# A change to a kernel

A Trainium2 kernel in raw Bass. Each change is traced through the code before it is run; then its result is given, and at the end why.

## The inputs

From the reference program:

~~~python
kernel_name = 'mk_xattn_ffn_d4_seqx_r4_6c7928'
~~~

The reference program's inputs, by name, type and shape:

~~~text
x: float32 [8, 256, 256]
ctx_1024: float32 [8, 77, 256]
fside_BxSxS2_0: float32 [8, 256, 77]
mask_BxS2_ik0: int32 [8, 77]
mask_BxS2_if0: int32 [8, 77]
L0_xattn_w_q: float32 [256, 256]
L0_xattn_b_q: float32 [256]
L0_xattn_w_k: float32 [256, 256]
L0_xattn_b_k: float32 [256]
L0_xattn_w_v: float32 [256, 256]
L0_xattn_b_v: float32 [256]
L0_xattn_w_o: float32 [256, 256]
L0_xattn_b_o: float32 [256]
L0_ffn_W_r: float32 [256, 256]
L0_ffn_W_k: float32 [256, 256]
L0_ffn_W_v: float32 [256, 256]
L0_ffn_mu_r: float32 [256]
L0_ffn_mu_k: float32 [256]
L1_ffn_w_router: float32 [8, 256]
L1_ffn_w1: float32 [8, 256, 352]
L1_ffn_w2: float32 [8, 352, 256]
L1_ffn_w3: float32 [8, 256, 352]
L2_xattn_W: float32 [256, 256]
L2_xattn_b: float32 [256]
L2_ffn_gate_w: float32 [8, 256]
L2_ffn_shared_gate: float32 [512, 256]
L2_ffn_shared_up: float32 [512, 256]
L2_ffn_shared_down: float32 [256, 512]
L2_ffn_r_gate: float32 [8, 512, 256]
L2_ffn_r_up: float32 [8, 512, 256]
L2_ffn_r_down: float32 [8, 256, 512]
L3_xattn_Wq: float32 [256, 256]
L3_xattn_Wk: float32 [256, 256]
L3_xattn_Wv: float32 [256, 256]
L3_xattn_Wo: float32 [256, 256]
L3_ffn_weight_int8: int8 [256, 256]
L3_ffn_weight_scale: float32 [256, 1]
L3_ffn_bias: float32 [256]
~~~

## The kernel

This version passes the check below. Parts that the changes do not touch are left out, as marked.

~~~python
from contextlib import ExitStack
import numpy as np
import concourse.bass as bass
import concourse.mybir as mybir
F32 = mybir.dt.float32
BF16 = mybir.dt.bfloat16
I32 = mybir.dt.int32
I8 = mybir.dt.int8
U32 = mybir.dt.uint32
ALU = mybir.AluOpType
ACT = mybir.ActivationFunctionType
AX = mybir.AxisListType
P = 128
B, S, D = 8, 256, 256
SK = 77
DH = 16
G = D // P
HG = P // DH
T = S // P
NT = B * T
UNITS = G * T
E = 8
F1, F2 = 352, 512
EPS = 1e-5
NEG = -1e30
# ... lines 26 to 33 stand in the diff
    if not isinstance(count, int) or count > 0:
        engine.wait_ge(semaphore, count)
def software_pipeline(engine, body, slots, depth, warm, batches=B):
    total = batches * slots
    for s in range(warm * slots):
        body(s // slots, s % slots, lambda lag, s=s: lag <= s)
    with engine.Fori(warm, batches) as b:
        for j in range(slots):
# ... lines 42 to 47 stand in the diff
            return ctx.enter_context(nc.sbuf_tensor(name, shape, dt))
        def sem(name):
            return ctx.enter_context(nc.semaphore(name))
        X = sb("X", [P, NT, D])
        XT = sb("XT", [P, B, G, S + 1])
        ctxT = sb("ctxT", [P, G, B * SK])
        W = sb("W", [P, 4, G, D])
# ... lines 55 to 66 stand in the diff
        iota8 = sb("iota8", [P, E])
        LG = sb("LG", [P, NT, E])
# ... lines 69 to 72 left out
        MEANS = sb("MEANS", [P, NT])
        RSTDS = sb("RSTDS", [P, NT])
# ... lines 75 to 78 left out
        score = sb("score", [P, NT])
        gsum = sb("gsum", [P, NT])
# ... lines 81 to 96 stand in the diff
        BIAS = BIASf.rearrange("p (n k) -> p n k", n=NT)
        Z = BIASf.rearrange("p (u k) -> p u k", u=2)
# ... lines 99 to 105 stand in the diff
        mx, sm, rs = small[:, 0], small[:, 1], small[:, 2]
        tAf, tBf, xrf, xkf, kreluf, ksqf, rsigf, rvf = carve((G * S,) * 8)
        halves = lambda f: f.rearrange("p (g s) -> p g s", g=G)
        tA, tB, xrT, xkT, krelu, ksq = map(halves, (tAf, tBf, xrf, xkf, kreluf, ksqf))
        rsig, rv = halves(rsigf), halves(rvf)
# ... lines 111 to 114 left out
        XS = XSf.rearrange("p (u g s) -> p u g s", u=2, g=G)
        SL = SLf.rearrange("p (u f) -> p u f", u=2)
# ... lines 117 to 124 stand in the diff
        LTs = LTf[0:E]
        hot, picked = (f.rearrange("p (k t e) -> p k t e", k=2, e=E) for f in (hotf, pickedf))
# ... lines 127 to 134 left out
        WBF = WBf.bitcast(BF16)[:, 0:G * D].rearrange("p (g n) -> p g n", g=G)
        QI = QIf.bitcast(BF16)[:, 0:G * S].rearrange("p (g s) -> p g s", g=G)
# ... lines 137 to 152 stand in the diff
        lt_psum = sem("lt_psum"); lt_ready = sem("lt_ready"); lg_psum = sem("lg_psum"); lg_ready = sem("lg_ready")
        route_dve = sem("route_dve"); route_act = sem("route_act")
        xs_ready = sem("xs_ready"); h_psum = sem("h_psum"); silu_ready = sem("silu_ready"); hh_ready = sem("hh_ready")
        ht_psum = sem("ht_psum"); ht_ready = sem("ht_ready"); y_psum = sem("y_psum"); y_taken = sem("y_taken"); y_ready = sem("y_ready")
        rows_ready = sem("rows_ready"); scattered = [sem(f"scattered{i}") for i in range(4)]
        slots_zeroed = sem("slots_zeroed")
        rows_in = [sem(f"rows_in{i}") for i in range(2)]; rows_out = [sem(f"rows_out{i}") for i in range(2)]
        xt2_psum = sem("xt2_psum")
        gathered = [sem(f"gathered{i}") for i in range(4)]; gathered_used = sem("gathered_used"); tri_ready = sem("tri_ready")
        taken_ready = sem("taken_ready"); count_psum = sem("count_psum")
        qi_ready = sem("qi_ready"); f_psum = sem("f_psum"); f_taken = sem("f_taken")
# ... lines 164 to 168 left out
        NORM = dict(setup=0, a0=8, f0=16, m1=24, n4=32, a2=40, n6=48, a3=56)
        SUM = dict(a0=0, f0=8, m1=16, a2=24, a3=32)
        LAYER = dict(a0=0, a2=1, a3=2)
        TOPK = dict(e1=2, e2=1)
        SLOTS = {s: NT * k + E - 1 for s, k in TOPK.items()}
        FIRST = dict(e1=0, s2=SLOTS["e1"], e2=SLOTS["e1"] + NT)
        FIRST_X = dict(e1=0, e2=SLOTS["e1"])
        WIDTH = dict(e1=F1, s2=F2, e2=F2)
# ... lines 177 to 183 left out
        def moved(stage, q, pairs=0):
# ... lines 185 to 196 left out
        def hold(engine):
            engine.nop().then_inc(held, 1)
        def xt_of(b):
            return XT[:, bass.ds(b, 1), :, 1:S + 1].rearrange("p o g s -> p (o g) s")
        def x_of(b):
            return X[:, bass.ds(b * T, T), :]
        def repeat(ap, n):
            return ap.unsqueeze(1).to_broadcast([ap.shape[0], n, ap.shape[1]])
        def spread(ap, n):
            return ap.unsqueeze(2).to_broadcast([ap.shape[0], ap.shape[1], n])
        def l1_w(e, k):
            base = e * (2 * G * F1 + 3 * D) + k * G * F1
            return WE[:, base:base + G * F1].rearrange("p (g f) -> p g f", g=G)
        def l1_wd(e):
            base = e * (2 * G * F1 + 3 * D) + 2 * G * F1
            return WE[:, base:base + 3 * D].rearrange("p (c d) -> p c d", c=3)
        def l2_w(e, k):
            base = e * EW + k * G * F2
            return WE[:, base:base + G * F2].rearrange("p (g f) -> p g f", g=G)
        def l2_wd(e):
            base = e * EW + 2 * G * F2
            return WE[:, base:base + 4 * D].rearrange("p (c d) -> p c d", c=4)
        @block.sync
        def _(sp):
# ... lines 221 to 224 left out
            sp.dma_start(X[:, :, :], a["x"].rearrange("b (t p) d -> p (b t) d", p=P)).then_inc(x_loaded, 16)
# ... lines 226 to 231 left out
            everywhere(MASKI, "mask0", small_loaded)
# ... lines 233 to 240 stand in the diff
                for k, name in enumerate(("L1_w1", "L1_w3")):
# ... lines 242 to 244 left out
                sp.dma_start(l1_wd(e)[0:F1 - 2 * P, 2], w2[2 * P:F1]).then_inc(moe_loaded, 16)
# ... lines 246 to 248 left out
            sp.dma_start(V, a["ctx"].rearrange("b k d -> k b d")).then_inc(ctx_loaded, 16)
            sp.wait_ge(stage_done, 4 * ST["f0"])
            square(0, "L2_WT")
            sp.dma_start(WR[:, :, :], a["L1_wrT"].rearrange("(g p) n -> p g n", p=P)).then_inc(w_loaded, 16)
            def expert_tiles(stage):
                xs, ys = a[BUFS[stage][0]], a[BUFS[stage][1]]
                first = FIRST_X[stage]
                def body(i, live):
                    if live(0):
                        n, q = first + i[0], i[1]
                        after(sp, xt2_psum, n - 1)
                        sp.dma_start(XR[:, q], xs[bass.ds((n - first) * P, P)]).then_inc(rows_in[q], 16)
                    if live(4):
                        n, q = first + i[0] - 4, i[1]
                        sp.wait_ge(y_ready, n + 1)
                        sp.dma_start(ys[bass.ds((n - first) * P, P)], YO[:, q]).then_inc(rows_out[q], 16)
# ... lines 265 to 268 left out
            expert_tiles("e1")
# ... lines 270 to 289 left out
            expert_tiles("e2")
            sp.wait_ge(stage_done, 4 * ST["a3"])
# ... lines 292 to 295 left out
            with sp.Fori(0, B) as b:
                sp.wait_ge(x_final, b + 1)
                sp.dma_start(a["out"][bass.ds(b, 1)].rearrange("o (t p) d -> p (o t) d", p=P), x_of(b)).then_inc(stored, 16)
# ... lines 299 to 317 stand in the diff
                def block_diagonal_keys(b, g):
                    after(pool, s_psum, u0 + UNITS * b - 2 + 2 * g)
# ... lines 320 to 357 stand in the diff
            for e in range(E):
                pool.memset(iota8[:, e:e + 1], float(e))
            pool.drain()
            pool.affine_select(out=ident[:, :], in_=ident[:, :], compare_op=ALU.not_equal, fill=1.0, base=0,
                               pattern=[[-1, P]], channel_multiplier=1)
            pool.affine_select(out=headmask[:, :], in_=headmask[:, :], compare_op=ALU.is_ge, fill=0.0, base=0,
# ... lines 364 to 378 stand in the diff
            end_stage(pool, "a0")
            def ffn_body(b, j, live):
                if live(0):
                    after(pool, mixed, b)
                    for dst, k in ((tA, 4), (tB, 5)):
                        for g in range(G):
# ... lines 385 to 403 stand in the diff
                slots = a[BUFS[stage][0]]
                for t in range(NT):
                    pool.wait_ge(rows_ready, first + t + 1)
                    for k in range(TOPK[stage]):
                        pool.indirect_dma_start(slots[:, :], bass.IndirectOffsetOnAxis(ap=slot_u[:, k, t:t + 1], axis=0),
                                                XD[:, t % buffers], None).then_inc(scattered[t % buffers], 16)
# ... lines 410 to 416 stand in the diff
                    after(pool, gathered_used, first + t - 3)
# ... lines 418 to 427 stand in the diff
                pool.drain()
                pool.affine_select(out=tri, in_=tri, compare_op=ALU.is_gt, fill=0.0, base=0,
                                   pattern=[[1, P]], channel_multiplier=-1)
# ... lines 431 to 441 stand in the diff
            triangle()
            end_stage(pool, "r2")
            scatter("e2", NT, 2)
# ... lines 445 to 451 stand in the diff
            pool.wait_ge(part_amax, 1)
            pool.partition_all_reduce(qsc[:, 1:2], qsc[:, 0:1], P, bass.bass_isa.ReduceOp.max).then_inc(all_amax, 1)
            end_stage(pool, "q3")
        @block.scalar
        def _(act):
            def xt_evacuate(n, b):
                act.wait_ge(xt_psum, n + 1)
                hold(act)
                act.activation(xt_of(b), PS[:, BANK_X].rearrange("p (g s) -> p g s", g=G), ACT.Copy).then_inc(xt_ready, 1)
# ... lines 461 to 463 left out
            def keys_evacuate(first, bias):
                for g in range(G):
                    act.wait_ge(kt_psum, first + g + 1)
                    dst = KT[:, g].rearrange("p (i n) -> p i n", i=2)
                    src = PS[:, 2 * g:2 * g + 2, 0:KW // 2]
                    if bias:
                        act.activation(dst, src, ACT.Identity, bias=vecs[:, 1, g:g + 1]).then_inc(kt_ready, 1)
                    else:
                        act.activation(dst, src, ACT.Copy).then_inc(kt_ready, 1)
            def attention(stage):
# ... lines 474 to 482 stand in the diff
                        hold(act)
                        if stage == "a2":
                            act.activation(QT, xt_of(b), ACT.Copy, scale=DH ** -0.5).then_inc(q_ready, 1)
                        else:
                            n_q = q0 + b
                            act.wait_ge(q_psum, n_q + 1)
                            for g in range(G):
                                src = PS[:, BANK_X, g * S:(g + 1) * S]
                                if stage == "a0":
                                    last = act.activation(QT[:, g], src, ACT.Identity, scale=DH ** -0.5,
                                                          bias=vecs[:, 0, g:g + 1])
# ... lines 494 to 513 stand in the diff
            plain_norm("setup")
            end_stage(act, "setup")
            attention("a0")
# ... lines 517 to 527 stand in the diff
            end_stage(act, "f0")
            def mlp_body(b, j, live):
                if live(0):
                    act.wait_ge(g_psum, b + 1)
                    act.wait_ge(o_psum, SUM["m1"] + b)
                    act.activation(gel, PS[0:SK, 0, 0:S], ACT.Gelu_apprx_tanh).then_inc(g_ready, 1)
# ... lines 534 to 548 left out
            def experts(stage):
                F, u0 = WIDTH[stage], FIRST[stage]
                chunks = -(-F // P)
                def body(i, live):
# ... lines 553 to 593 left out
        def _(dve):
            def add_sum(stage, b, bank=BANK_X, row=None, times=None):
                if row is not None:
                    dve.tensor_tensor(x_of(b), x_of(b), repeat(row, T), ALU.add)
                    dve.drain()
                dve.wait_ge(o_psum, SUM[stage] + b + 1)
                result = PS[:, bank].rearrange("p (t d) -> p t d", t=T)
                if times is not None:
                    dve.tensor_tensor(rv, result, times, ALU.mult)
                    dve.drain()
                    result = rv
                dve.tensor_tensor(x_of(b), x_of(b), result, ALU.add)
                dve.drain()
            def row_stats(n, b):
# ... lines 608 to 622 stand in the diff
                    src = PS[0:SK, (4, 5, 6, 0)[i]].rearrange("k (b d) -> k b d", b=2)
                    if bias:
                        last = dve.tensor_tensor(V[:, 2 * i:2 * i + 2], src, repeat(rows[0:SK, 0], 2), ALU.add)
                    else:
                        last = dve.tensor_copy(V[:, 2 * i:2 * i + 2], src)
# ... lines 628 to 647 stand in the diff
                            dve.tensor_scalar(z, s, 0.0, NEG, ALU.is_equal, ALU.mult)
                            dve.drain()
                            dve.tensor_tensor(SC[:, q].rearrange("p (i n) -> p i n", i=2), s, z, ALU.add)
                        else:
                            bias = BIAS[:, bass.ds(T * bt + t, 1), :].unsqueeze(1).to_broadcast([P, 2, HG // 2, SK])
                            dve.tensor_tensor(SC[:, q].rearrange("p (i h k) -> p i h k", i=2, k=SK),
# ... lines 654 to 668 stand in the diff
            dve.tensor_scalar(vecs[:, 4:6], vecs[:, 2:4], -1.0, 1.0, ALU.mult, ALU.add)
# ... lines 670 to 673 left out
            by_tile = lambda ap: ap.rearrange("p (b k) -> p b k", b=B).unsqueeze(2).to_broadcast([P, B, T, SK])
            dve.tensor_tensor(bias4, bias4, by_tile(MASKF), ALU.mult)
# ... lines 676 to 681 stand in the diff
            dve.wait_ge(x_loaded, 16)
            plain_norm("setup")
# ... lines 684 to 709 stand in the diff
                while reach < n:
                    dve.tensor_tensor(keep(pong, reach, n), keep(ping, reach, n), keep(ping, 0, n - reach), ALU.add)
# ... lines 712 to 803 left out
            def experts(stage):
                F, u0 = WIDTH[stage], FIRST[stage]
                def body(i, live):
                    if stage == "s2" and live(0):
                        rows_out_of_x(i[0], i[1], i[2] * 16 + SCATTERED)
                    if live(1):
                        u, q = u0 + i[0] - 1, 1 - i[1]
                        dve.wait_ge(silu_ready, u + 1)
                        after(dve, ht_psum, u - 1)
                        dve.tensor_tensor(HH[:, q, 0:F], PS[:, 2 * q + 1, 0:F], SL[:, q, 0:F], ALU.mult).then_inc(hh_ready, 1)
                    if live(3):
                        u, q = u0 + i[0] - 3, 1 - i[1]
                        y = PS[:, 6, 0:D]
                        if stage == "s2":
                            x = X[:, bass.ds(i[0] - 3, 1), :].rearrange("p o d -> p (o d)")
                            dve.drain()
                            dve.wait_ge(y_psum, u + 1)
                            dve.tensor_tensor(x, x, y, ALU.add).then_inc(y_taken, 1)
                        else:
                            dve.wait_ge(y_psum, u + 1)
                            after(dve, rows_out[q], moved(stage, q, i[2] - (2 if i[1] == 0 else 1)))
                            dve.tensor_copy(YO[:, q], y).then_inc(y_taken, 1)
                            dve.drain().then_inc(y_ready, 1)
                tile_pipeline(dve, body, NT if stage == "s2" else SLOTS[stage], 3)
                end_stage(dve, stage)
# ... lines 829 to 836 stand in the diff
                        dve.wait_ge(gathered[j], i * (16 * K) + (before + 16 * K))
                        x = X[:, bass.ds(t, 1), :].rearrange("p o d -> p (o d)")
                        for k in range(K):
# ... lines 840 to 844 left out
                            else:
                                last = dve.tensor_tensor(x, x, YG[:, j, k], ALU.add)
# ... lines 847 to 852 stand in the diff
            experts("e1")
# ... lines 854 to 898 left out
        def _(pe):
# ... lines 900 to 933 left out
            def two_chunks(bank, weights, moving):
                for g in range(G):
                    for c in range(G):
                        last = pe.matmul(PS[:, bank, g * S:(g + 1) * S], weights[:, c, g * P:(g + 1) * P], moving(c),
                                         start=c == 0, stop=c == G - 1)
                return last
            def xt_moving(b):
                return lambda c: XT[:, bass.ds(b, 1), c, 1:S + 1].rearrange("p o s -> p (o s)")
            def attention(stage):
                layer, norms = LAYER[stage], NORM[stage]
                u0, b0 = B * UNITS * layer, B * layer
                wo = W[:, 0 if stage == "a2" else 3]
                def body(b, j, live):
                    if j == 0 and live(0) and stage != "a2":
# ... lines 948 to 953 stand in the diff
                        g, t = jj // T, jj % T
                        pe.wait_ge(kbd_ready, G * (b0 + bb) + g + 1)
                        pe.wait_ge(q_ready, b0 + bb + 1)
                        after(pe, max_ready, u - 1)
                        for i in range(2):
                            last = pe.matmul(PS[:, 2 * q + i, 0:KW // 2], QT[:, g, t * P:(t + 1) * P],
# ... lines 960 to 992 stand in the diff
            keys_and_values(0, 0)
# ... lines 994 to 996 left out
            attention("a0")
# ... lines 998 to 1007 stand in the diff
                    two_tiles(6, ksq, W[:, 2]).then_inc(o_psum, 1)
                if live(2):
                    pe.wait_ge(xt_ready, NORM["f0"] + b - 2)
# ... lines 1011 to 1014 left out
            def mlp_body(b, j, live):
# ... lines 1016 to 1035 left out
                def body(b, j, live):
                    if live(0):
                        after(pe, lt_ready, first + b)
                        for c in range(G):
                            last = pe.matmul(PS[0:E, 0, 0:S], WR[:, c], xt_moving(b)(c), start=c == 0, stop=c == G - 1)
                        last.then_inc(lt_psum, 1)
                    if live(1):
                        pe.wait_ge(lt_ready, first + b)
                        after(pe, lg_ready, first + b - 1)
                        hold(pe)
                        for t in range(T):
                            last = pe.transpose(PS[:, 1, t * E:(t + 1) * E], LTs[:, t * P:(t + 1) * P], ident[0:E, 0:E])
                        last.then_inc(lg_psum, 1)
# ... lines 1049 to 1152 left out
~~~

## The check

Each version is built for the chip and then run in the instruction-level simulator with its race detector on. The run must end, and the outputs must be finite and agree with the reference within bounds. A version can fail by a data race, a semaphore race, a deadlock, NaN or inf, wrong values, a read of memory that it has not written, or a refusal by the build. The simulator fills memory that was never written with NaN and refuses most reads of bytes that still belong to an earlier tile. The race detector takes semaphore waits and drains, with what follows from them, as order. Queue order serves between TensorE's matmuls and transposes, except in the row-tile case below; on another engine it does not order a compute instruction's write after an earlier compute instruction's read, whatever the distance. It also counts as data races, when nothing orders them, two engines on one PSUM bank and 32-partition quadrant, reads included; two matmuls from different row tiles of one tiling mode into one bank and quadrant; and two Pool instructions in which different Q7 cores both read or both write the same 16 partitions, the cores being counted from each operand's start partition. A wait on an engine's compute instruction covers its earlier compute instructions. Most reads of SBUF or PSUM bytes last written under another tensor's name are refused, padding included.

## Change 1, to the kernel above

~~~diff
--- before.py
+++ after.py
@@ -26,8 +26,12 @@
 PAD = -1e9
 ROUND = 12582912.0
 KW = HG * SK
-VW = HG * (P + DH)
+HALF = P // 2
+LEFT = SK - HALF
+CHUNKS = HG // 2
+PW = CHUNKS * P + HG * LEFT
 EW = 3 * G * F2
+ZT = 12
 def at_most(n, limit):
     return min(n, limit) if isinstance(n, int) else n
 def after(engine, semaphore, count):
@@ -42,6 +46,7 @@
             body(b, j, lambda lag: True)
     for s in range(total, total + depth):
         body(s // slots, s % slots, lambda lag, s=s: s < total + lag)
+TMP = 8440
 def build(nc, a):
     with ExitStack() as ctx:
         def sb(name, shape, dt=F32):
@@ -55,12 +60,14 @@
         WE = sb("WE", [P, E * EW])
         ident = sb("ident", [P, P])
         headmask = sb("headmask", [P, HG])
+        leftmask = sb("leftmask", [P, HG])
+        spreader = sb("spreader", [P, HG * LEFT])
         causal = sb("causal", [P, SK])
         vecs = sb("vecs", [P, 6, G])
         rows = sb("rows", [P, 2, D])
         halfpow = sb("halfpow", [P, T])
         mv = sb("mv", [P, T, 2])
-        rstd = sb("rstd", [P, T])
+        veps = sb("veps", [P, T])
         epsv = sb("epsv", [P, T])
         amax = sb("amax", [P, B])
         qsc = sb("qsc", [P, 4])
@@ -81,16 +88,17 @@
         WR = sb("WR", [P, G, E])
         VEND = E * EW - B * D
         V = WE[0:SK, VEND:].rearrange("k (b d) -> k b d", b=B)
-        VP = sb("VP", [SK, G, VW])
-        tmp = sb("tmp", [P, 7600])
+        VP = sb("VP", [P, G, CHUNKS, 2 * DH])
+        VL = sb("VL", [P, G, P])
+        tmp = sb("tmp", [P, TMP])
         def carve(sizes):
             at, views = 0, []
             for n in sizes:
                 views.append(tmp[:, at:at + n])
                 at += n
             return views
-        BIASf, MASKF, KTf, KBDf, SCf, PTf, QTf, OTf = carve(
-            (NT * SK, B * SK, G * B * SK, G * KW, 2 * KW, HG * P, G * S, G * S))
+        BIASf, MASKF, KTf, KBDf, SCf, PNf, PTf, QTf, OTf = carve(
+            (NT * SK, B * SK, G * B * SK, G * KW, 2 * KW, 2 * PW, (CHUNKS + 1) * P, G * S, G * S))
         small = sb("small", [P, 3, 2, HG])
         XN = sb("XN", [P, T, D])
         st = sb("st", [P, T, 6])
@@ -99,7 +107,8 @@
         KT = KTf.rearrange("p (g n) -> p g n", g=G)
         KBD = KBDf.rearrange("p (g n) -> p g n", g=G)
         SC = SCf.rearrange("p (u n) -> p u n", u=2)
-        PT = PTf[0:SK]
+        PN = PNf.rearrange("p (u n) -> p u n", u=2)
+        PT = PTf
         QT = QTf.rearrange("p (g s) -> p g s", g=G)
         OT = OTf.rearrange("p (g s) -> p g s", g=G)
         MASKI = KBDf[:, 0:B * SK].bitcast(I32)
@@ -117,8 +126,8 @@
         HH = HHf.rearrange("p (u f) -> p u f", u=2)
         HT = HTf.rearrange("p (u c s) -> p u c s", u=2, s=P)
         XR, YO, XD = (f.rearrange("p (u d) -> p u d", d=D) for f in (XRf, YOf, XDf))
-        YG = tmp[:, 7600 - 8 * D:7600].rearrange("p (u k d) -> p u k d", k=2, d=D)
-        zeros = WE[:, E * (2 * G * F1 + 3 * D):E * (2 * G * F1 + 3 * D) + NT * D]
+        YG = tmp[:, TMP - 8 * D:TMP].rearrange("p (u k d) -> p u k d", k=2, d=D)
+        zeros = WE[:, E * (2 * G * F1 + 3 * D):E * (2 * G * F1 + 3 * D) + ZT * D]
         LTf, tri, ones, hotf, takenf, countf, wholef, tilesf, pastf, iota_f, iota_p, owner, slotff, pickedf = carve(
             (S, P, P, 2 * NT * E, NT * E, 4 * NT * E, E * NT, 4 * E, (2 * NT + E - 1) * E, 2 * NT + E - 1, NT,
              2 * NT + E - 1, 2 * NT, 2 * NT * E))
@@ -137,16 +146,20 @@
         QA, QB, R1 = map(halves, (QAf, QBf, R1f))
         PS = ctx.enter_context(nc.psum_tensor("PS", [P, 8, 512], F32))
         BANK_PT, BANK_OT, BANK_X = 4, 6, 7
+        transposed = PS[:, BANK_PT:BANK_PT + 2].rearrange("p u n -> p (u n)")
+        PT_PSUM = transposed[:, 0:(CHUNKS + 1) * P]
+        VL_PSUM = PS[0:HG * LEFT, BANK_X, 0:D]
         x_loaded = sem("x_loaded"); ctx_loaded = sem("ctx_loaded"); small_loaded = sem("small_loaded")
         w_loaded = sem("w_loaded"); moe_loaded = sem("moe_loaded"); mask_loaded = sem("mask_loaded")
         last_loaded = sem("last_loaded"); const_ready = sem("const_ready"); stage_done = sem("stage_done")
         kt_psum = sem("kt_psum"); v_psum = sem("v_psum"); kt_ready = sem("kt_ready"); v_ready = sem("v_ready")
         q_psum = sem("q_psum"); q_ready = sem("q_ready"); kbd_ready = sem("kbd_ready"); vp_ready = sem("vp_ready")
-        s_psum = sem("s_psum"); max_ready = sem("max_ready"); shifted = sem("shifted"); exp_done = sem("exp_done")
+        vl_psum = sem("vl_psum"); vl_ready = sem("vl_ready")
+        s_psum = sem("s_psum"); max_ready = sem("max_ready"); rstd_ready = sem("rstd_ready"); exp_done = sem("exp_done")
         rsum_ready = sem("rsum_ready"); p_ready = sem("p_ready"); pt_psum = sem("pt_psum"); pt_ready = sem("pt_ready")
         pv_done = sem("pv_done"); ot_ready = sem("ot_ready")
         o_psum = sem("o_psum"); stats_ready = sem("stats_ready"); xn_ready = sem("xn_ready")
-        xt_psum = sem("xt_psum"); xt_ready = sem("xt_ready"); amax_ready = sem("amax_ready")
+        xt_psum = sem("xt_psum"); xt_ready = sem("xt_ready")
         prev_ready = sem("prev_ready"); mixed = sem("mixed"); r_psum = sem("r_psum"); k_psum = sem("k_psum")
         r_ready = sem("r_ready"); krelu_ready = sem("krelu_ready"); ksq_ready = sem("ksq_ready")
         ctxs_ready = sem("ctxs_ready"); g_psum = sem("g_psum"); g_ready = sem("g_ready")
@@ -233,8 +246,8 @@
             sp.dma_start(BIAS, a["bias"].rearrange("b (t p) k -> p (b t) k", p=P)).then_inc(small_loaded, 16)
             sp.wait_ge(const_ready, 1)
             for buf, n in (("xs1", SLOTS["e1"]), ("xs2", SLOTS["e2"])):
-                for i in range(0, n, NT):
-                    m = min(NT, n - i)
+                for i in range(0, n, ZT):
+                    m = min(ZT, n - i)
                     sp.dma_start(a[buf][i * P:(i + m) * P].rearrange("(i p) d -> p i d", p=P),
                                  zeros[:, 0:m * D].rearrange("p (i d) -> p i d", i=m)).then_inc(slots_zeroed, 16)
             for e in range(E):
@@ -299,19 +312,13 @@
             sp.wait_ge(stored, 16 * B)
         @block.gpsimd
         def _(pool):
-            def norm_rows(n, b, amax_of=None):
+            def deviations(n, b):
+                pool.drain()
                 pool.wait_ge(stats_ready, n + 1)
-                after(pool, xt_psum, n)
-                if amax_of is not None:
-                    after(pool, amax_ready, b)
-                pool.tensor_tensor(rstd[:, :], mv[:, :, 1], epsv[:, :], ALU.add)
+                pool.tensor_tensor(veps[:, :], mv[:, :, 1], epsv[:, :], ALU.add)
+                pool.tensor_copy(MEANS[:, bass.ds(b * T, T)], mv[:, :, 0])
                 pool.drain()
-                pool.tensor_tensor(rstd[:, :], rstd[:, :], halfpow[:, :], ALU.pow)
-                pool.tensor_copy(MEANS[:, bass.ds(b * T, T)], mv[:, :, 0])
-                pool.tensor_tensor(XN[:, :, :], x_of(b), mv[:, :, 0:1].to_broadcast([P, T, D]), ALU.subtract)
-                pool.drain()
-                pool.tensor_copy(RSTDS[:, bass.ds(b * T, T)], rstd[:, :])
-                pool.tensor_tensor(XN[:, :, :], XN[:, :, :], spread(rstd[:, :], D), ALU.mult).then_inc(xn_ready, 1)
+                pool.tensor_tensor(RSTDS[:, bass.ds(b * T, T)], veps[:, :], halfpow[:, :], ALU.pow).then_inc(rstd_ready, 1)
             def attention(stage, keys):
                 layer, norms = LAYER[stage], NORM[stage]
                 u0 = B * UNITS * layer
@@ -320,38 +327,38 @@
                     k = keys[:, g, bass.ds(b * SK, SK)]
                     pool.tensor_tensor(KBD[:, g].rearrange("p (h k) -> p h k", h=HG), repeat(k, HG),
                                        spread(headmask[:, :], SK), ALU.mult).then_inc(kbd_ready, 1)
-                def pad_values(b, g):
+                def pair_values(b, g):
                     after(pool, pv_done, u0 + UNITS * b - 2 + 2 * g)
-                    v = V[:, bass.ds(b, 1), g * P:(g + 1) * P].rearrange("k o (h d) -> k (o h) d", h=HG)
-                    pool.tensor_copy(VP[:, g].rearrange("k (h n) -> k h n", h=HG)[:, :, 0:DH], v).then_inc(vp_ready, 1)
+                    v = V[0:HALF, bass.ds(b, 1), g * P:(g + 1) * P].rearrange("k o (m i d) -> k (o m) i d", i=2, d=DH)
+                    pool.tensor_copy(VP[0:HALF, g, :, 0:DH], v[:, :, 0])
+                    pool.tensor_copy(VP[HALF:P, g, :, DH:2 * DH], v[:, :, 1]).then_inc(vp_ready, 1)
                 def body(b, j, live):
+                    if j == 2 and live(10):
+                        deviations(norms + b - 2, b - 2)
                     if j == 0 and live(0):
                         block_diagonal_keys(b, 0)
-                    if j == 1 and live(1):
-                        block_diagonal_keys(b, 1)
-                    if live(1):
-                        u, q = u0 + UNITS * b + j - 1, (j - 1) % 2
-                        pool.wait_ge(max_ready, u + 1)
-                        s = SC[:, q].rearrange("p (h k) -> p h k", h=HG)
-                        pool.tensor_tensor(s, s, spread(mx[:, q], SK), ALU.subtract).then_inc(shifted, 1)
-                    if j == 2 and live(2):
-                        pad_values(b, 0)
-                    if j == 0 and live(4):
-                        pad_values(b - 1, 1)
                     if live(2):
                         u, q = u0 + UNITS * b + j - 2, j % 2
                         pool.wait_ge(rsum_ready, u + 1)
+                        after(pool, pt_psum, u - 1)
                         s = SC[:, q].rearrange("p (h k) -> p h k", h=HG)
-                        pool.tensor_tensor(s, s, spread(rs[:, q], SK), ALU.mult).then_inc(p_ready, 1)
-                    if j == 1 and live(9):
-                        norm_rows(norms + b - 2, b - 2, amax if stage == "a3" else None)
-                software_pipeline(pool, body, UNITS, 10, 2)
+                        pool.tensor_tensor(PN[:, q, 0:CHUNKS * P].rearrange("p (h k) -> p h k", h=HG), s[:, :, 0:HALF],
+                                           spread(rs[:, q], HALF), ALU.mult)
+                        pool.tensor_tensor(PN[:, q, CHUNKS * P:PW].rearrange("p (h k) -> p h k", h=HG), s[:, :, HALF:SK],
+                                           spread(rs[:, q], LEFT), ALU.mult).then_inc(p_ready, 1)
+                    if j == 1 and live(0):
+                        block_diagonal_keys(b, 1)
+                    if j >= 2 and live(0):
+                        pair_values(b, j - 2)
+                software_pipeline(pool, body, UNITS, 8, 2)
             pool.memset(epsv[:, :], EPS)
             pool.memset(halfpow[:, :], -0.5)
             pool.memset(ident[:, :], 0.0)
             pool.memset(headmask[:, :], 1.0)
             pool.memset(causal[:, :], 0.0)
-            pool.memset(VP[:, :, :], 0.0)
+            pool.memset(VP[:, :, :, :], 0.0)
+            pool.memset(leftmask[:, :], 1.0)
+            pool.memset(spreader[:, :], 0.0)
             pool.memset(XT[:, :, :, 0:1], 0.0)
             pool.memset(zeros, 0.0)
             pool.iota(iota_i[:, :], pattern=[[1, SLOTS["e1"]]], base=0, channel_multiplier=0)
@@ -364,15 +371,21 @@
                                pattern=[[-DH, HG]], channel_multiplier=1)
             pool.affine_select(out=causal[:, :], in_=causal[:, :], compare_op=ALU.is_ge, fill=NEG, base=0,
                                pattern=[[-1, SK]], channel_multiplier=1)
+            pool.affine_select(out=leftmask[:, :], in_=leftmask[:, :], compare_op=ALU.is_ge, fill=0.0, base=0,
+                               pattern=[[-LEFT, HG]], channel_multiplier=1)
+            pool.affine_select(out=spreader[:, :].rearrange("p (h i) -> p h i", h=HG),
+                               in_=spreader[:, :].rearrange("p (h i) -> p h i", h=HG), compare_op=ALU.not_equal, fill=1.0,
+                               base=-HALF, pattern=[[0, HG], [-1, LEFT]], channel_multiplier=1)
             pool.drain()
             pool.affine_select(out=headmask[:, :], in_=headmask[:, :], compare_op=ALU.is_ge, fill=0.0, base=DH - 1,
                                pattern=[[DH, HG]], channel_multiplier=-1)
+            pool.affine_select(out=leftmask[:, :], in_=leftmask[:, :], compare_op=ALU.is_ge, fill=0.0, base=LEFT - 1,
+                               pattern=[[LEFT, HG]], channel_multiplier=-1)
             pool.drain().then_inc(const_ready, 1)
             pool.wait_ge(x_loaded, 16)
             def plain_norm(stage):
-                norm_rows(NORM[stage], 0)
-                with pool.Fori(1, B) as b:
-                    norm_rows(NORM[stage] + b, b)
+                with pool.Fori(0, B) as b:
+                    deviations(NORM[stage] + b, b)
             plain_norm("setup")
             end_stage(pool, "setup")
             attention("a0", KT)
@@ -385,19 +398,16 @@
                             prev = XT[:, bass.ds(b, 1), g, 0:S].rearrange("p o s -> p (o s)")
                             last = pool.tensor_tensor(dst[:, g], prev, vecs[:, k, g:g + 1].to_broadcast([P, S]), ALU.mult)
                     last.then_inc(prev_ready, 1)
-                if live(1):
-                    pool.wait_ge(krelu_ready, b)
-                    after(pool, o_psum, SUM["f0"] + b - 1)
-                    pool.tensor_tensor(ksq, krelu, krelu, ALU.mult).then_inc(ksq_ready, 1)
-                    norm_rows(NORM["f0"] + b - 1, b - 1)
+                if live(2):
+                    deviations(NORM["f0"] + b - 2, b - 2)
             software_pipeline(pool, ffn_body, 1, 2, 2)
             end_stage(pool, "f0")
             def mlp_body(b, j, live):
                 if live(0):
                     after(pool, g_psum, b)
                     pool.tensor_copy(ctxS, ctxT[:, :, bass.ds(b * SK, SK)]).then_inc(ctxs_ready, 1)
-                if live(1):
-                    norm_rows(NORM["m1"] + b - 1, b - 1)
+                if live(2):
+                    deviations(NORM["m1"] + b - 2, b - 2)
             software_pipeline(pool, mlp_body, 1, 2, 2)
             end_stage(pool, "m1")
             def scatter(stage, first, buffers):
@@ -410,7 +420,7 @@
             def all_rows_out(following):
                 for q in range(2):
                     pool.wait_ge(rows_out[q], moved(following, q))
-            def gather(stage, first):
+            def gather(stage, first, norms):
                 slots = a[BUFS[stage][1]]
                 K = TOPK[stage]
                 for t in range(NT):
@@ -418,10 +428,9 @@
                     for k in range(K):
                         pool.indirect_dma_start(YG[:, t % 4, k], None, slots[:, :],
                                                 bass.IndirectOffsetOnAxis(ap=slot_u[:, k, t:t + 1], axis=0)).then_inc(gathered[t % 4], 16)
-                    if t % T == T - 1:
-                        if t // T >= 1:
-                            norm_rows(NORM[dict(e1="n4", e2="n6")[stage]] + t // T - 1, t // T - 1)
-                norm_rows(NORM[dict(e1="n4", e2="n6")[stage]] + B - 1, B - 1)
+                    if t % T == T - 1 and t > T:
+                        deviations(norms + t // T - 1, t // T - 1)
+                deviations(norms + B - 1, B - 1)
             def triangle():
                 pool.memset(tri, 1.0)
                 pool.memset(ones, 1.0)
@@ -431,11 +440,11 @@
                 pool.drain().then_inc(tri_ready, 1)
             triangle()
             end_stage(pool, "r1")
-            pool.wait_ge(slots_zeroed, 16 * (-(-SLOTS["e1"] // NT) - (-SLOTS["e2"] // NT)))
+            pool.wait_ge(slots_zeroed, 16 * (-(-SLOTS["e1"] // ZT) - (-SLOTS["e2"] // ZT)))
             scatter("e1", 0, 4)
             end_stage(pool, "e1")
             all_rows_out("e2")
-            gather("e1", 0)
+            gather("e1", 0, NORM["n4"])
             end_stage(pool, "n4")
             attention("a2", ctxT)
             end_stage(pool, "a2")
@@ -445,7 +454,7 @@
             end_stage(pool, "s2")
             end_stage(pool, "e2")
             all_rows_out(None)
-            gather("e2", NT)
+            gather("e2", NT, NORM["n6"])
             end_stage(pool, "n6")
             attention("a3", KT)
             end_stage(pool, "a3")
@@ -474,9 +483,14 @@
                 layer, norms = LAYER[stage], NORM[stage]
                 u0, b0 = B * UNITS * layer, B * layer
                 def body(b, j, live):
-                    if j == 0 and live(8):
-                        act.wait_ge(pv_done, u0 + UNITS * (b - 1))
-                        after(act, o_psum, SUM[stage] + b - 2)
+                    if live(3):
+                        u = u0 + UNITS * b + j - 3
+                        act.wait_ge(pt_psum, u + 1)
+                        after(act, pv_done, u)
+                        act.activation(PT, PT_PSUM, ACT.Copy).then_inc(pt_ready, 1)
+                    if j == 3 and live(7):
+                        act.wait_ge(pv_done, u0 + UNITS * b)
+                        after(act, o_psum, SUM[stage] + b - 1)
                         act.activation(OT, PS[:, BANK_OT].rearrange("p (g s) -> p g s", g=G), ACT.Copy).then_inc(ot_ready, 1)
                     if j == 0 and live(0):
                         after(act, s_psum, u0 + UNITS * b)
@@ -494,20 +508,18 @@
                                 else:
                                     last = act.activation(QT[:, g], src, ACT.Copy, scale=DH ** -0.5)
                             last.then_inc(q_ready, 1)
-                    if live(2):
-                        u, q = u0 + UNITS * b + j - 2, j % 2
-                        act.wait_ge(shifted, u + 1)
-                        act.activation(SC[:, q], SC[:, q], ACT.Exp).then_inc(exp_done, 1)
-                    if live(3):
-                        u = u0 + UNITS * b + j - 3
-                        act.wait_ge(pt_psum, u + 1)
-                        after(act, pv_done, u)
-                        act.activation(PT.rearrange("k (i n) -> k i n", i=2), PS[0:SK, BANK_PT:BANK_PT + 2],
-                                       ACT.Copy).then_inc(pt_ready, 1)
-                    if j == 2 and live(10):
+                    if live(1):
+                        u, q = u0 + UNITS * b + j - 1, (j - 1) % 2
+                        act.wait_ge(max_ready, u + 1)
+                        after(act, rsum_ready, u - 1)
+                        for h in range(HG):
+                            s = SC[:, q, h * SK:(h + 1) * SK]
+                            last = act.activation(s, s, ACT.Exp, bias=mx[:, q, h:h + 1], accum_out=sm[:, q, h:h + 1])
+                        last.then_inc(exp_done, 1)
+                    if j == 3 and live(11):
                         xt_evacuate(norms + b - 2, b - 2)
                 q0 = 0 if stage == "a0" else B
-                software_pipeline(act, body, UNITS, 11, 2)
+                software_pipeline(act, body, UNITS, 8, 2)
                 end_stage(act, stage)
             act.wait_ge(small_loaded, 16 * 5)
             keys_evacuate(0, True)
@@ -517,11 +529,14 @@
             def ffn_body(b, j, live):
                 if live(0):
                     act.wait_ge(k_psum, b + 1)
-                    after(act, ksq_ready, b)
                     act.activation(krelu, PS[:, 1].rearrange("p (g s) -> p g s", g=G), ACT.Relu).then_inc(krelu_ready, 1)
+                    act.drain()
+                    after(act, o_psum, SUM["f0"] + b)
+                    act.activation(ksq, krelu, ACT.Square).then_inc(ksq_ready, 1)
                     act.wait_ge(r_psum, b + 1)
                     act.wait_ge(stats_ready, NORM["f0"] + b)
                     act.activation(rsig, PS[:, 0].rearrange("p (g s) -> p g s", g=G), ACT.Sigmoid).then_inc(r_ready, 1)
+                    act.drain()
                 if live(2):
                     xt_evacuate(NORM["f0"] + b - 2, b - 2)
             software_pipeline(act, ffn_body, 1, 2, 2)
@@ -608,15 +623,27 @@
                 dve.drain()
                 for t in range(T):
                     dve.bn_stats(st[:, t], X[:, bass.ds(b * T + t, 1), :].rearrange("p o d -> p (o d)"))
-                after(dve, xn_ready, n)
+                after(dve, rstd_ready, n)
                 hold(dve)
                 dve.drain()
                 for t in range(T):
                     last = dve.bn_aggr(mv[:, t], st[:, t])
                 last.then_inc(stats_ready, 1)
+            def normalise(n, b):
+                dve.wait_ge(rstd_ready, n + 1)
+                after(dve, xt_psum, n)
+                for t in range(T):
+                    row = b * T + t
+                    last = dve.tensor_scalar(XN[:, t], X[:, bass.ds(row, 1), :].rearrange("p o d -> p (o d)"),
+                                             MEANS[:, bass.ds(row, 1)], RSTDS[:, bass.ds(row, 1)], ALU.subtract, ALU.mult)
+                last.then_inc(xn_ready, 1)
             def plain_norm(stage):
-                with dve.Fori(0, B) as b:
-                    row_stats(NORM[stage] + b, b)
+                def body(b, j, live):
+                    if live(0):
+                        row_stats(NORM[stage] + b, b)
+                    if live(1):
+                        normalise(NORM[stage] + b - 1, b - 1)
+                software_pipeline(dve, body, 1, 1, 1)
             def values_evacuate(first, bias):
                 for i in range(4):
                     dve.wait_ge(v_psum, first + i + 1)
@@ -628,20 +655,18 @@
                 last.then_inc(v_ready, 1)
             def attention(stage):
                 layer, norms = LAYER[stage], NORM[stage]
-                u0 = B * UNITS * layer
+                u0, b0 = B * UNITS * layer, B * layer
                 def body(b, j, live):
                     if live(2):
                         u, q = u0 + UNITS * b + j - 2, j % 2
                         dve.wait_ge(exp_done, u + 1)
                         after(dve, p_ready, u - 1)
-                        dve.tensor_reduce(sm[:, q], SC[:, q].rearrange("p (h k) -> p h k", h=HG), AX.X, ALU.add)
-                        dve.drain()
                         dve.reciprocal(rs[:, q], sm[:, q]).then_inc(rsum_ready, 1)
                     if live(1):
                         u, q, t = u0 + UNITS * b + j - 1, (j - 1) % 2, (j - 1) % T
                         bt = b if j >= 1 else b - 1
                         dve.wait_ge(s_psum, u + 1)
-                        after(dve, pt_psum, u - 1)
+                        after(dve, p_ready, u - 1)
                         s = PS[:, 2 * q:2 * q + 2, 0:KW // 2]
                         if stage == "a3":
                             z = Z[:, q].rearrange("p (i n) -> p i n", i=2)
@@ -654,15 +679,25 @@
                                               s.rearrange("p i (h k) -> p i h k", k=SK), bias, ALU.add)
                         dve.drain()
                         dve.tensor_reduce(mx[:, q], SC[:, q].rearrange("p (h k) -> p h k", h=HG), AX.X,
-                                          ALU.max).then_inc(max_ready, 1)
+                                          ALU.max, negate=True).then_inc(max_ready, 1)
+                    if j == 3 and live(0):
+                        dve.wait_ge(vl_psum, b0 + b + 1)
+                        after(dve, pv_done, u0 + UNITS * b)
+                        dve.tensor_tensor(VL[0:HG * LEFT].rearrange("k g (h d) -> k g h d", h=HG),
+                                          VL_PSUM.rearrange("k (g h d) -> k g h d", g=G, h=HG),
+                                          spread(leftmask[0:HG * LEFT, :], DH).unsqueeze(1).to_broadcast([HG * LEFT, G, HG, DH]),
+                                          ALU.mult).then_inc(vl_ready, 1)
                     if j == 1 and live(9):
                         add_sum(stage, b - 2, row=None if stage == "a3" else rows[:, 1])
                         row_stats(norms + b - 2, b - 2)
-                    if stage == "a3" and j == 2 and live(10):
-                        dve.wait_ge(xn_ready, norms + b - 1)
-                        dve.tensor_reduce(amax[:, bass.ds(b - 2, 1)], XN[:, :, :], AX.XY, ALU.max,
-                                          apply_absolute_value=True).then_inc(amax_ready, 1)
-                software_pipeline(dve, body, UNITS, 11, 2)
+                    if j == 2 and live(10):
+                        normalise(norms + b - 2, b - 2)
+                        if stage == "a3":
+                            dve.drain()
+                            dve.tensor_reduce(amax[:, bass.ds(b - 2, 1)], XN[:, :, :], AX.XY, ALU.max,
+                                              apply_absolute_value=True)
+                            dve.drain()
+                software_pipeline(dve, body, UNITS, 8, 2)
                 end_stage(dve, stage)
             dve.wait_ge(small_loaded, 16 * 5)
             dve.tensor_scalar(MASKF, MASKI, 0, None, ALU.not_equal)
@@ -676,6 +711,7 @@
             dve.drain()
             dve.tensor_tensor(bias4, bias4, by_tile(pad), ALU.add)
             values_evacuate(0, True)
+            dve.memset(PS[96:P, BANK_PT + 1, 0:P], 0.0)
             dve.wait_ge(kt_ready, G)
             dve.tensor_tensor(KT, KT, repeat(MASKF, G), ALU.mult)
             dve.tensor_scalar(vecs[:, 0], vecs[:, 0], DH ** -0.5, None, ALU.mult)
@@ -684,26 +720,30 @@
             end_stage(dve, "setup")
             attention("a0")
             def ffn_body(b, j, live):
+                if live(3):
+                    normalise(NORM["f0"] + b - 3, b - 3)
                 if live(0):
                     dve.wait_ge(prev_ready, b + 1)
-                    after(dve, k_psum, b)
+                    after(dve, r_psum, b)
                     for dst, prev, k in ((xrT, tA, 2), (xkT, tB, 3)):
                         for g in range(G):
                             now = XT[:, bass.ds(b, 1), g, 1:S + 1].rearrange("p o s -> p (o s)")
                             last = dve.scalar_tensor_tensor(out=dst[:, g], in0=now, scalar=vecs[:, k, g:g + 1],
                                                             in1=prev[:, g], op0=ALU.mult, op1=ALU.add)
                     last.then_inc(mixed, 1)
-                if live(1):
-                    dve.wait_ge(r_ready, b)
-                    add_sum("f0", b - 1, bank=6, times=rsig)
-                    row_stats(NORM["f0"] + b - 1, b - 1)
-            software_pipeline(dve, ffn_body, 1, 2, 2)
+                if live(2):
+                    dve.wait_ge(r_ready, b - 1)
+                    add_sum("f0", b - 2, bank=6, times=rsig)
+                    row_stats(NORM["f0"] + b - 2, b - 2)
+            software_pipeline(dve, ffn_body, 1, 3, 3)
             end_stage(dve, "f0")
             def mlp_body(b, j, live):
-                if live(1):
-                    add_sum("m1", b - 1, bank=6)
-                    row_stats(NORM["m1"] + b - 1, b - 1)
-            software_pipeline(dve, mlp_body, 1, 2, 2)
+                if live(3):
+                    normalise(NORM["m1"] + b - 3, b - 3)
+                if live(2):
+                    add_sum("m1", b - 2, bank=6)
+                    row_stats(NORM["m1"] + b - 2, b - 2)
+            software_pipeline(dve, mlp_body, 1, 3, 3)
             end_stage(dve, "m1")
             def running_sums(ping, pong, n, keep):
                 reach = 1
@@ -829,8 +869,8 @@
             def add_gathered(to, norm, first):
                 K, before = TOPK[to], 0 if to == "e1" else SCATTERED
                 dve.drain()
-                with dve.Fori(0, B // 2) as i:
-                    for j in range(2 * T):
+                def body(i, j, live):
+                    if live(0):
                         t = i * 2 * T + j
                         if j:
                             dve.drain()
@@ -847,6 +887,11 @@
                         last.then_inc(gathered_used, 1)
                         if j % T == T - 1:
                             row_stats(NORM[norm] + i * 2 + j // T, i * 2 + j // T)
+                    if j % T == 0 and live(T):
+                        b = i * 2 + j // T - 1
+                        dve.drain()
+                        normalise(NORM[norm] + b, b)
+                software_pipeline(dve, body, 2 * T, T, 1, B // 2)
             route("r1", 0)
             for t in range(NT):
                 rows_out_of_x(t, t % 4, 16 * 2 * (t // 4))
@@ -948,6 +993,14 @@
                         after(pe, q_ready, b0 + b)
                         after(pe, xt_ready, norms + b - 2)
                         two_chunks(BANK_X, W[:, 0], xt_moving(b)).then_inc(q_psum, 1)
+                    if live(3):
+                        u, q = u0 + UNITS * b + j - 3, (j - 3) % 2
+                        pe.wait_ge(p_ready, u + 1)
+                        after(pe, pt_ready, u)
+                        for c in range(CHUNKS + 1):
+                            n = min(P, PW - c * P)
+                            last = pe.transpose(PT_PSUM[0:n, c * P:(c + 1) * P], PN[:, q, c * P:c * P + n], ident[:, :])
+                        last.then_inc(pt_psum, 1)
                     if live(1):
                         u, q = u0 + UNITS * b + j - 1, (j - 1) % 2
                         bb, jj = (b, j - 1) if j >= 1 else (b - 1, UNITS - 1)
@@ -960,33 +1013,36 @@
                                              KBD[:, g, i * (KW // 2):(i + 1) * (KW // 2)], start=True, stop=True)
                         last.then_inc(s_psum, 1)
                     if live(3):
-                        u, q = u0 + UNITS * b + j - 3, (j - 3) % 2
-                        pe.wait_ge(p_ready, u + 1)
-                        after(pe, pt_ready, u)
-                        for h in range(HG):
-                            last = pe.transpose(PS[0:SK, BANK_PT + h // 4, (h % 4) * P:(h % 4 + 1) * P],
-                                                SC[:, q, h * SK:(h + 1) * SK], ident[:, :])
-                        last.then_inc(pt_psum, 1)
-                    if live(4):
-                        u = u0 + UNITS * b + j - 4
-                        g, t = j // T, j % T
+                        u = u0 + UNITS * b + j - 3
+                        bb, jj = (b, j - 3) if j >= 3 else (b - 1, j + 1)
+                        g, t = jj // T, jj % T
                         pe.wait_ge(pt_ready, u + 1)
-                        pe.wait_ge(vp_ready, G * (b0 + b - 1) + g + 1)
-                        if j == 0:
-                            after(pe, ot_ready, b0 + b - 1)
-                        for h in range(HG):
-                            last = pe.matmul(PS[:, BANK_OT, g * S + t * P:g * S + (t + 1) * P],
-                                             VP[:, g, h * P:(h + 1) * P], PT[:, h * P:(h + 1) * P],
-                                             start=h == 0, stop=h == HG - 1)
+                        pe.wait_ge(vp_ready, G * (b0 + bb) + g + 1)
+                        pe.wait_ge(vl_ready, b0 + bb + 1)
+                        if jj == 0:
+                            after(pe, ot_ready, b0 + bb)
+                        cols = slice(g * S + t * P, g * S + (t + 1) * P)
+                        n = HG * LEFT
+                        pe.matmul(PS[:, BANK_OT, cols], VL[0:n, g], PT[0:n, CHUNKS * P:], start=True, stop=False)
+                        for c in range(CHUNKS):
+                            last = pe.matmul(PS[2 * DH * c:2 * DH * (c + 1), BANK_OT, cols], VP[:, g, c],
+                                             PT[:, c * P:(c + 1) * P], start=False, stop=True)
                         last.then_inc(pv_done, 1)
-                    if j == 0 and live(8):
+                    if j == 1 and live(9):
                         pe.wait_ge(ot_ready, b0 + b - 1)
                         pe.wait_ge(q_ready, at_most(b0 + b + 1, b0 + B))
                         after(pe, xt_ready, norms + b - 2)
                         two_tiles(BANK_X, OT, wo).then_inc(o_psum, 1)
-                    if j == 2 and live(10):
+                    if j == 2 and live(0):
+                        pe.wait_ge(q_ready, b0 + b + 1)
+                        after(pe, xt_ready, norms + b - 2)
+                        after(pe, stats_ready, norms + b - 1)
+                        v = V[:, bass.ds(b, 1), :].rearrange("k o d -> k (o d)")
+                        pe.matmul(VL_PSUM, spreader[0:SK, :], v, start=True, stop=True).then_inc(vl_psum, 1)
+                    if j == 3 and live(11):
+                        pe.wait_ge(vl_ready, at_most(b0 + b + 1, b0 + B))
                         transpose_rows(norms + b - 2)
-                software_pipeline(pe, body, UNITS, 11, 2)
+                software_pipeline(pe, body, UNITS, 8, 2)
                 end_stage(pe, stage)
             pe.wait_ge(ctx_loaded, 16)
             pe.wait_ge(w_loaded, 16 * 4)
@@ -998,10 +1054,10 @@
             def ffn_body(b, j, live):
                 if live(0):
                     pe.wait_ge(mixed, b + 1)
+                    after(pe, krelu_ready, b)
+                    two_chunks(1, W[:, 1], lambda c: xkT[:, c]).then_inc(k_psum, 1)
                     after(pe, r_ready, b)
                     two_tiles(0, xrT, W[:, 0]).then_inc(r_psum, 1)
-                    after(pe, krelu_ready, b)
-                    two_chunks(1, W[:, 1], lambda c: xkT[:, c]).then_inc(k_psum, 1)
                 if live(1):
                     pe.wait_ge(ksq_ready, b)
                     pe.wait_ge(stats_ready, NORM["f0"] + b - 1)
~~~

### Trace

1. Hunks in order.
- Constants: HALF=64, LEFT=13, CHUNKS=4, PW=616, ZT=12, TMP=8440.
- New `leftmask`, `spreader`, `veps`, `VL`; `VP` becomes [128,2,4,32]; `PN` is carved, `PT` spans 128 partitions; `YG`, `zeros` resized.
- `PT_PSUM` (banks 4, 5), `VL_PSUM` (bank 7); semaphores `vl_psum`, `vl_ready`, `rstd_ready` added, `shifted`, `amax_ready` dropped.
- SP: zeroing in steps of 12.
- Pool: `deviations`, `pair_values`, `PN` writes, new masks, depth 8, `ksq` removed, `gather` count.
- ACT: Exp with `bias`, `accum_out`; `OT` copy at j=3; Square.
- DVE: `normalise`, negated max, `VL`, PSUM memset, longer lags.
- PE: five transposes, new PV group, `VL_PSUM` matmul, k before r.

2. Space. The carve sums 1232+616+1232+1232+1232+1232+640+512+512 = 8440 = TMP. SBUF change per partition: `tmp` +3360 B, masks +448 B, `VP` 9216→1024 B, `VL` +1024 B: net −3360 B. `zeros` covers 17408..20480, below VEND=22528. SP issues 4+2 DMAs for 39 and 23 tiles; the wait evaluates to 16·(4+2).

3. Does depth 8 drop lags 9 to 11? total=32, so the tail runs s=32..39. Batch 7 is due at b=9: j=1 is s=37<41, j=2 is s=38<42, j=3 is s=39<43. `OT` at lag 7 runs at s=35 and not at s=39. Each count reaches 8 per stage.

4. Softmax slots, unit u, q=u%2. DVE rewrites `SC[:, q]` and `mx[:, q]` after `p_ready` ≥ u−1, which covers both Pool reads of unit u−2 and, through `rsum_ready` and `exp_done`, its Exp. `sm` is guarded by `after(act, rsum_ready, u - 1)`, `rs` by `after(dve, p_ready, u - 1)`, `PN` by `after(pool, pt_psum, u - 1)`. With `negate=True` the bias is −max, as the removed subtraction required.

5. Cycle at (b, 3)? PE issues transposes of 4b, scores of 4b+2, then PV of 4b. PV needs `pt_ready` (first ACT block of the slot), `vp_ready` 2b+1 (Pool j=2), `vl_ready` b+1 and `ot_ready` b. DVE produces `vl_ready` after `s_psum` 4b+3, issued before the PV, and `pv_done` 4b, issued at j=2. ACT's `OT` copy needs `pv_done` 4b and `o_psum` b−1 from (b,1). Every producer precedes the wait.

6. Bank 7 rotation: q at j=0, output projection at j=1, `VL_PSUM` at j=2, transposes at j=3. The projection waits `q_ready` b+1. The `VL_PSUM` matmul waits `stats_ready` norms+b−1, which follows `add_sum` of b−2. The transposes wait `vl_ready` b+1. For b=0 and 1 the PV's `vl_ready` wait stands before the next q write. At b=9 the projection waits `xt_ready` norms+7, the evacuation of batch 6. No two engines share the bank unordered.

7. Unwritten bytes. The fifth transpose has n = 616−512 = 104 and writes partitions 0..103 of bank 5, columns 0..127. ACT copies 128 partitions; `dve.memset(PS[96:P, BANK_PT + 1, 0:P], 0.0)` supplies 104..127 before `end_stage(dve, "setup")`. PE reads only `PT[0:n, CHUNKS * P:]`. Setup's PE use of bank 5 is left out.

8. PV group. `start=True` with `VL[0:n, g]` writes all four quadrants of the 128 columns; the four `start=False` matmuls add at partitions 0, 32, 64, 96, the tile positions that the Trainium skill page "TensorE: Matmul & The Clock Gate" lists. All operands start at partition 0, one row tile. Chunk c holds head 2c in rows 0..63 and head 2c+1 in rows 64..127, matching `VP`, whose off-diagonal blocks stay at the memset zero. `spreader` selects key 64+i; `leftmask` keeps rows 13h..13h+12.

9. Norm chain. `row_stats` rewrites `mv` after `rstd_ready` ≥ n, whose increment sits on the last Pool instruction and covers the two reads of `mv`. `veps` is guarded by the opening `pool.drain()`. `normalise` takes over `after(dve, xt_psum, n)`; the `amax_ready` wait is replaced by drains around the reduce. In f0, DVE trip b+1 waits `r_psum` b+1, now the later of the two matmul groups, so `xkT` is covered. `krelu` and `ksq` are ordered by the two ACT drains and `o_psum`. Statistics of batch b−1 arrive in DVE trip b+1 and need only PE trip b, so ACT's `stats_ready` wait is met. `gather` skips t=1 and runs batches 0..6 at t=3..15, then 7.

10. The new Pool copy: `pool.tensor_copy(VP[HALF:P, g, :, DH:2 * DH], v[:, :, 1])`, with `v = V[0:HALF, ...]`. Counting from the output's start partition 64, cores 0..3 write partitions 64..127. Every full-height Pool write starts at partition 0, so cores 4..7 write those same partitions. Is such a write unordered against the copy? At s=2 (b=0, j=2) Pool waits `rsum_ready` ≥ 1, issues the two `PN[:, 0, ...]` writes over 128 partitions, and enters `pair_values(0, 0)`. There `after(pool, pv_done, -2)` emits nothing and no drain is present, since `deviations` is not live before s=10. The copy therefore follows the `PN` writes in queue order alone. The Trainium skill page "GPSIMD Engine Reference" warns that consecutive Pool instructions are no barrier between cores: each core moves on when its own share is done. The check counts different cores writing the same 16 partitions as a race; the wording is by partition, with read pairs included, and does not ask for common bytes. Core 0 (copy) and core 4 (`PN`) both write partitions 64..79.

11. Later trips. At (4,2) the wait is `pv_done` ≥ 14, implying `p_ready` ≥ 14, while the `PN` write just issued carries `p_ready` 17. At s=3 the `PN` writes of unit 1 follow the copy after a `rsum_ready` wait that does not derive from `vp_ready`. At (7,3) the pattern repeats. The removed `pad_values` kept both operands at partition 0, so the pair is new.

12. Legality. Pool touches only SBUF; the `VL` product has one PSUM input; the PSUM memset is fp32 at partition 96. Whether the builder accepts a Pool copy between different start partitions, `negate`, or register-offset pointer scalars such as `MEANS[:, bass.ds(row, 1)]`, the Trainium skill does not say.

13. Weighing. Space, counts, bank rotation and values close on printed lines. The open fault is step 10: in stage a0 at s=2 the partition-shifted `VP` write meets the unordered `PN` writes, on every schedule. A build refusal from step 12 would come earlier but rests on unknown builder behaviour; a pass would need the core rule to apply to shared bytes only. The forecast is a data race between Pool instructions.

Verdict before the run: it fails with a data race (chance of passing: 17 in 100).

### Result

The version failed with a data race.

~~~text
RaceCondition: Serialization hazard (Pool instruction with Q7 core 4 writing SBUF partitions 64-79 then Pool instruction with Q7 core 0 writing SBUF partitions 64-79): the earlier instruction is Pool instruction #59 and engine Pool is only synchronized with Pool instructions through #56 when the current instruction issues; two Q7 cores both reading, or both writing, the same 16 SBUF partitions at the same time can corrupt data and hang the Pool engine (seen on trn2 hardware). Make the Pool engine wait for the earlier instruction's completion before it issues the current one.
Earlier instruction:
I-409 :  PL TensorTensor out=[dt.float32@tmp_set+6056:[[8440, 128], [1, 104]]] in=[dt.float32@tmp_set+4376:[[8440, 128], [77, 8], [1, 13]], dt.float32@small_set+32:[[48, 128], [1, 8], [0, 13]]] op=AluOpType.mult  update:S[p_ready]++1
Current instruction:
I-411 :  PL TensorCopy out=[dt.float32@VP_set+16400:[[256, 64], [32, 4], [1, 16]]] in=[dt.float32@WE_set+22544:[[24576, 64], [32, 4], [1, 16]]]  update:S[vp_ready]++1
~~~

## Trying a fix

Step 10 found this: I-411 is the shifted `VP` copy (core 0), I-409 the second `PN` write (core 4), both on partitions 64-79. A drain must precede the copy, and another must follow it, because the next slot's `PN` writes (step 11) collide too.

~~~diff
--- before.py
+++ after.py
@@ -332,5 +332,7 @@
                     v = V[0:HALF, bass.ds(b, 1), g * P:(g + 1) * P].rearrange("k o (m i d) -> k (o m) i d", i=2, d=DH)
                     pool.tensor_copy(VP[0:HALF, g, :, 0:DH], v[:, :, 0])
+                    pool.drain()
                     pool.tensor_copy(VP[HALF:P, g, :, DH:2 * DH], v[:, :, 1]).then_inc(vp_ready, 1)
+                    pool.drain()
                 def body(b, j, live):
                     if j == 2 and live(10):
~~~

Both drains stand inside `pair_values`, so every shifted copy, in warm slots and looped slots alike, is ordered after earlier Pool writes and before later ones. They wait only for Pool's own instructions, change no semaphore count and take no space, so no cycle of waits arises. What remains is a fault that the first one hid, since the run stopped early in a0: the new PV group, the `normalise` chain or left-out lines. Chance of passing: 77 in 100.

The patched version passed the check.

With the two drains the check reports no race and no second fault; the patched version was not run on a chip. The patch cures the fault: it orders the cores' writes and keeps the paired `VP` layout on Pool. It gives up the overlap of the shifted copy with the Pool instructions around it. Neither drain was tested alone.

## Why change 1 failed

The deciding rule comes from the check and the message: two Q7 cores may not both write the same 16 partitions unordered, even in different tensors. Before the change the `pad_values` copy started at partition 0, so each partition kept one core.

The message says that such a pair can corrupt data and hang Pool on trn2. A chip run: not run.

The trace in hindsight. The forecast was right, and step 10 decided it.

Step 9's "need only PE trip b" is false: DVE trip b+1 also waits `prev_ready` ≥ b+2 and `r_ready` ≥ b. The conclusion held. Step 1 is wrong that `YG` is resized: it keeps 8 * D columns and only moves to the end of the longer `tmp`.

The doubts of step 12 are settled: the patched version keeps the shifted Pool copy, `negate` and the `MEANS` pointer scalars, and it passed. Step 13's doubt about shared bytes is settled: the pair spans `tmp` and `VP`. Step 7 rested on left-out lines (`end_stage`, setup's use of bank 5). Step 13 goes too far in saying that the bank rotation closes on printed lines: the body of `transpose_rows`, on which step 6 rests, is left out.

To carry over. When a change adds a Pool instruction with an operand whose start partition differs from that of other Pool instructions, count the Q7 cores from each start and look for a wait or drain that orders any two instructions in which different cores both read, or both write, the same 16 partitions, whatever the tensors. Evaluate guarded waits such as `after` on the first trip, where the count can be non-positive.
